# A change to a kernel

A Trainium2 kernel in raw Bass. Each change is traced through the code before it is run; then its result is given, and at the end why.

## The inputs

From the reference program:

~~~python
kernel_name = 'mk_recurrent_d1_jaxref_r8_f4af7a'
~~~

The reference program's inputs, by name, type and shape:

~~~text
L0_attn_x: float32 [4, 256, 512]
L0_attn_wq: float32 [512, 4096]
L0_attn_wk: float32 [512, 1024]
L0_attn_wv: float32 [512, 1024]
L0_attn_wo: float32 [4096, 512]
L0_ffn_w1: int32 [5504, 64]
L0_ffn_s1: float32 [11008]
L0_ffn_w2: int32 [5504, 64]
L0_ffn_s2: float32 [11008]
L0_ffn_w3: int32 [5504, 64]
L0_ffn_s3: float32 [11008]
~~~

## The kernel

This version passes the check below. Parts that the changes do not touch are left out, as marked.

~~~python
from contextlib import ExitStack
from functools import partial
import numpy as np
import concourse.bass as bass
from concourse import mybir
B, SEQ, D = 4, 256, 512
HD, NQ, NKV = 128, 32, 8
GH = NQ // NKV
HALF = HD // 2
F = 1376
GROUP = 64
P = 128
TOK = B * SEQ
NT = TOK // P
DT = D // P
IT = 512
FT = -(-F // P)
FR = F - (FT - 1) * P
PK = DT * P
# ... lines 20 to 26 left out
VH = NKV * HD // 2
VU = 4 * NT // 2
W2R = 6
LOWS = CHUNKS - 1
ALL_Y = NT * NKV
C_COS, C_SIN, C_MASK, C_ID, C_W = 0, SEQ, 2 * SEQ, 2 * SEQ + 4 * P, 2 * SEQ + 5 * P
def build(nc, x, wq, wk, wv, wo, w13, s13, w2, s2, const, shifts, out):
# ... lines 34 to 41 left out
    with ctx:
        def sb(name, shape, dt, at=ctx):
            return at.enter_context(nc.sbuf_tensor(name, shape, dt))
        def sem(name):
            return ctx.enter_context(nc.semaphore(name))
        gate = sb("gate", [P, NT, D], f32)
# ... lines 48 to 50 left out
        ident = cst[:, C_ID:C_ID + P]
        raw = sb("raw", [P, RING, D], f32)
        wih = sb("wih", [P, 5, DT, P], f32r)
        wil = sb("wil", [P, 5, DT, P], f32r)
        xh = sb("xh", [P, DT, TOK], f32r)
        xl = sb("xl", [P, DT, TOK], f32r)
        main = ctx.enter_context(ExitStack())
        ffn = ctx.enter_context(ExitStack())
        W13h = sb("W13h", [P, 2, 2, DT, P], f32r, ffn)
        W13l = sb("W13l", [P, 2, 2, DT, P], f32r, ffn)
# ... lines 61 to 69 left out
        shc = sb("shc", [P, 6], i32, ffn)
        warm = sb("warm", [P, 4], f32, ffn)
        idle = sb("idle", [P, P], f32, ffn)
        stat = sb("stat", [P, NT, 6], f32, ffn)
        mv = sb("mv", [P, NT, 2], f32, ffn)
        std = sb("std", [P, 4, NT], f32, ffn)
        early = ffn.enter_context(ExitStack())
        xn = sb("xn", [P, NT, D], f32, early)
        wvh = sb("wvh", [P, 2, DT, VH], f32r, early)
        wvl = sb("wvl", [P, 2, DT, VH], f32r, early)
# ... lines 80 to 107 left out
        acc = sb("acc", [P, NT, D], f32, main)
        bank = [ctx.enter_context(nc.psum_tensor(f"bank{i}", [P, 512], f32)) for i in range(8)]
        S_B, PJ_B, T_B, O_B = bank[0:2], bank[2:4], bank[4:6], bank[6:8]
# ... lines 111 to 113 left out
        const_in, id_in, shift_in, out_done = sem("const_in"), sem("id_in"), sem("shift_in"), sem("out_done")
        x_in = [sem(f"x_in{i}") for i in range(NT)]
        w13_in = [[sem(f"w13_in{i}{m}") for m in range(2)] for i in range(2)]
        w2_in = [sem(f"w2_in{i}") for i in range(2)]
        raw_in = [sem(f"raw_in{i}") for i in range(RING)]
        stats_done, mv_done, ln_small, std_done = (
            sem("stats_done"), sem("mv_done"), sem("ln_small"), sem("std_done"))
        wvh_done, wvl_first, wvl_done, vu_ps = sem("wvh_done"), sem("wvl_first"), sem("wvl_done"), sem("vu_ps")
        v_even, v_odd = sem("v_even"), sem("v_odd")
        v_kept = [sem(f"v_kept{i}") for i in range(4)]
        v_in = [sem(f"v_in{i}") for i in range(2)]
        xn_first, xT_first, xh_first = sem("xn_first"), sem("xT_first"), sem("xh_first")
        xl_first = sem("xl_first")
        xn_here, xn_done, xT_ps, xh_done, xl_done = sem("xn_here"), sem("xn_done"), sem("xT_ps"), sem("xh_done"), sem("xl_done")
        nib_done, W13_done, W13h_done, W13l_first, W13l_done = (
            sem("nib_done"), sem("W13_done"), sem("W13h_done"), sem("W13l_first"), sem("W13l_done"))
        nib2_done, W2_done, W2h_done, W2l_done = (
            sem("nib2_done"), sem("W2_done"), sem("W2h_done"), sem("W2l_done"))
        warm_set, idle_set = sem("warm_set"), sem("idle_set")
        ab_ps, silu_done, h_done, hh_done, hl_done = (
            sem("ab_ps"), sem("silu_done"), sem("h_done"), sem("hh_done"), sem("hl_done"))
# ... lines 135 to 140 stand in the diff
        vh_done, vl_done, kept = sem("vh_done"), sem("vl_done"), sem("kept")
        pT_ps, ph_done, pl_done = sem("pT_ps"), sem("ph_done"), sem("pl_done")
        o_ps, oh_done, ol_done = sem("o_ps"), sem("oh_done"), sem("ol_done")
        y_ps, acc_done = sem("y_ps"), sem("acc_done")
        wh_done, wl_done, wl_here = sem("wh_done"), sem("wl_done"), sem("wl_here")
        rest_mul, rest_done = sem("rest_mul"), sem("rest_done")
        final, last_final = sem("final"), sem("last_final")
        def wait(eng, s, value):
            if isinstance(value, int) and value <= 0:
                return
            eng.wait_ge(s, value)
# ... lines 152 to 159 stand in the diff
            return [i in tiles for tiles in PARTS].index(True)
        def turn(t, half):
            return 2 * t + half
        def unit(n):
            return 2 * (n // 4) + n % 2, n // 2 % 2
        def raw_use(slot, n):
            return 16 * (n + (2 if slot < 2 * DT else 1))
        W2_AT = [()] + [(t - 1,) for t in range(1, FT - 2)] + [(FT - 3, FT - 2), (FT - 1,)]
        W2_ORDER = [range(NT)] * (FT // 2) + [(0, 1, 2, 3, 7, 6, 4, 5)]
# ... lines 169 to 178 left out
        def spread(ap, *sizes):
            return ap.to_broadcast(list(sizes))
# ... lines 181 to 190 left out
        def _(sp):
            def load_x(i):
                sp.dma_start(xn[:, i, :], x_v[:, i, :]).then_inc(x_in[i], 16)
            def load_wv(half, d):
                s = DT * half + d
                sp.dma_start(raw[:, s, :], wv[d * P:(d + 1) * P, half * VH:(half + 1) * VH]).then_inc(raw_in[s], 16)
            def load13(t, m):
                wait(sp, W13_done, 2 * t + m - 3)
                s = t % 2
                for half in range(2):
                    rows = slice(half * HALF, half * HALF + HALF)
                    sp.dma_start(pk[rows, s, m, :], w13[:, t, m, :]).then_inc(w13_in[s][m], 16)
                    sp.dma_start(sc[rows, s, m, :], s13[half, t, m:m + 1, :].to_broadcast([HALF, PK])) \
                        .then_inc(w13_in[s][m], 16)
            def load2(t):
                wait(sp, W2_done, t - 1)
                sp.dma_start(pk2[:, t % 2, :], w2[t]).then_inc(w2_in[t % 2], 16)
                sp.dma_start(sc2[:, t % 2, :], s2[t]).then_inc(w2_in[t % 2], 16)
            def keep_v(n):
                i, half = unit(n)
                if i % 2:
                    sp.wait_ge(v_odd, n // 2 + n % 2)
                else:
                    sp.wait_ge(v_even, n // 2 + 1)
                sp.dma_start(vals_v[:, i, half * VH:(half + 1) * VH], stage[:, n % 4, :]).then_inc(v_kept[n % 4], 16)
            load_x(0)
            load_wv(0, 0)
            load_wv(0, 1)
            load_x(1)
            load_wv(0, 2)
            load_wv(0, 3)
            for d in range(DT):
# ... lines 223 to 228 stand in the diff
            for n in range(VU // 2):
                keep_v(n)
            load13(2, 0)
            load13(2, 1)
            load2(0)
            for n in range(VU // 2, VU):
                keep_v(n)
            sp.dma_start(cst[:, 0:C_ID], const[:, 0:C_ID]).then_inc(const_in, 16)
            def load_in(slot, g, c):
                src = wk_v[:, :, bass.ds(g * HD, HD)] if c == 0 else \
                    wq_v[:, :, bass.ds(g * (GH * HD) + (c - 1) * HD, HD)]
                sp.dma_start(raw[:, slot, :].rearrange("p (t n) -> p t n", t=DT), src).then_inc(raw_in[slot], 16)
            def load_wo(slot, g, h):
                sp.dma_start(raw[:, slot, :], wo[bass.ds(g * (GH * HD) + h * HD, HD), :]).then_inc(raw_in[slot], 16)
            def load_v(g, bp):
# ... lines 244 to 251 stand in the diff
                load2(t - 2)
                if t == 3:
                    for c in range(5):
                        load_in(c, 0, c)
                    for h in range(GH):
# ... lines 257 to 259 left out
            sp.wait_ge(W2_done, FT)
            sp.wait_ge(hl_done, 2 * FT)
            for i in range(4):
                sp.wait_ge(v_kept[i], 16 * (VU // 4))
            for bp in range(2):
                load_v(0, bp)
            def group_loads(g, last):
                if not (isinstance(g, int) and g == 0):
                    for h in range(GH):
                        if h == 0:
                            sp.wait_ge(wl_here, g)
                        else:
                            wait(sp, wl_done, wo_low(g - 1, h) + 1)
                        load_wo(5 + h, g, h)
                if not last:
                    load_v(g + 1, 0)
                    load_v(g + 1, 1)
                    for c in range(5):
                        wait(sp, wl_done, in_low(g, c) + 1)
                        load_in(c, g + 1, c)
            group_loads(0, False)
            with sp.Fori(1, NKV - 1) as g:
                group_loads(g, False)
            group_loads(NKV - 1, True)
            for t in range(NT):
                if t == 5:
                    sp.wait_ge(wl_here, NKV)
                else:
                    sp.wait_ge(wl_done, (in_low(NKV - 1, t) if t < 5 else wo_low(NKV - 1, t - 5)) + 1)
                sp.dma_start(raw[:, t, :], x_v[:, t, :]).then_inc(raw_in[t], 16)
            for t in range(NT - 1):
                if t < NT - 2:
                    sp.wait_ge(final, t + 1)
                else:
                    sp.wait_ge(last_final, 1)
                sp.dma_start(out_v[:, t, :], gate[:, t, :]).then_inc(out_done, 16)
            for half in range(2):
                cols = slice(half * D // 2, (half + 1) * D // 2)
                sp.wait_ge(last_final, 2 + half)
                sp.dma_start(out_v[:, NT - 1, cols], gate[:, NT - 1, cols]).then_inc(out_done, 16)
            sp.wait_ge(out_done, 16 * (NT + 1))
        @block.gpsimd
        def _(pool):
# ... lines 303 to 307 left out
            def hid_lo(t, half):
                n = turn(t, half)
                pool.wait_ge(hh_done, n + 1)
                cols = slice(half * IT, half * IT + IT)
                nc.gpsimd.tensor_tensor(hl[:, t % 4, cols], act_h[:, n % 2, :], hh[:, t % 4, cols].bitcast(f32),
                                        ALU.subtract).then_inc(hl_done, 1)
            def w2_lo(t):
                pool.wait_ge(W2h_done, t + 1)
                nc.gpsimd.tensor_tensor(W2l[:, w2_slot(t), :], W2[:, t % 2, :], W2h[:, w2_slot(t), :].bitcast(f32),
                                        ALU.subtract).then_inc(W2l_done, 1)
            def wv_lo(half, d):
                s = DT * half + d
                pool.wait_ge(wvh_done, s + 1)
# ... lines 321 to 333 stand in the diff
            def w_lo(w, slot, hi, lo):
                pool.wait_ge(wh_done, w + 1)
                nc.gpsimd.tensor_tensor(lo, raw[:, slot, :], hi.bitcast(f32), ALU.subtract) \
                    .then_inc(wl_here if slot == 5 else wl_done, 1)
            def flat(ap):
                return ap.rearrange("p t n -> p (t n)")
# ... lines 340 to 350 left out
            def sin_part(g, bp, c):
# ... lines 352 to 354 left out
                nc.gpsimd.tensor_tensor(v, v, spread(sin.unsqueeze(1), P, 2, SEQ), ALU.mult).then_inc(sin_done, 1)
# ... lines 356 to 369 left out
            def near(g, bp, b):
                m = spread(keep.unsqueeze(1), P, GH, P)
                for p_, s_, out_ in ((ph, ph_done, ph), (pl, pl_done, pl)):
                    pool.wait_ge(s_, cnt(4, g, bp, 2 * b + 2))
                    wait(pool, o_ps, cnt(4, g, bp, 2 * b))
                    nc.gpsimd.tensor_tensor(out_[:, 2, :].rearrange("p (h n) -> p h n", h=GH),
                                            p_[:, 1, :].bitcast(f32).rearrange("p (h n) -> p h n", h=GH), m,
                                            ALU.mult).then_inc(kept, 1)
            def rest_product(t):
                pool.wait_ge(acc_done, 8 * (NKV - 2) + t + 1)
                pool.wait_ge(gate_done, NT)
                nc.gpsimd.tensor_tensor(acc[:, t, :], acc[:, t, :], gate[:, t, :], ALU.mult).then_inc(rest_mul, 1)
            def rest_sum(t):
                pool.wait_ge(rest_mul, t + 1)
                pool.wait_ge(raw_in[t], raw_use(t, NKV))
                nc.gpsimd.tensor_tensor(acc[:, t, :], acc[:, t, :], raw[:, t, :], ALU.add) \
                    .then_inc(rest_done, 1)
            def add_rest(t):
                pool.wait_ge(acc_done, 8 * (NKV - 1) + t + 1)
                nc.gpsimd.tensor_tensor(gate[:, t, :], gate[:, t, :], acc[:, t, :], ALU.add).then_inc(final, 1)
            def step(g, bp, last):
                ng, nbp = (g, 1) if bp == 0 else (g + 1, 0)
# ... lines 392 to 397 stand in the diff
                        add_rest(t)
                    return
                near(g, bp, 0)
                sin_part(ng, nbp, 0)
                if w:
                    for h in range(1, GH):
                        lo_wo(g, h)
                sin_part(ng, nbp, 1)
                sin_part(ng, nbp, 2)
                sin_part(ng, nbp, 3)
                near(g, bp, 1)
                sin_part(ng, nbp, 4)
# ... lines 410 to 416 stand in the diff
                        lo_in(g + 1, c)
                elif isinstance(g, int) and g == NKV - 2:
                    for t in range(4):
                        rest_product(t)
                        rest_sum(t)
            def group(g, last=False):
# ... lines 423 to 440 left out
        def _(act):
            def root(part):
                act.wait_ge(ln_small, 6 * part + 1)
                cols = slice(PARTS[part][0], PARTS[part][-1] + 1)
                nc.scalar.activation(std[:, 1, cols], std[:, 0, cols], ACT.Sqrt).then_inc(std_done, 1)
            def norm(i):
                act.wait_ge(ln_small, 6 * part_of(i) + 6)
                nc.scalar.activation(xn[:, i, :], xn[:, i, :], ACT.Identity, bias=std[:, 0, i:i + 1],
                                     scale=std[:, 3, i:i + 1]).then_inc(xn_done, 1)
            def x_hi(i):
                act.wait_ge(xT_ps, i + 1)
                nc.scalar.activation(xh[:, :, i * P:(i + 1) * P],
                                     bank[X_B[i]][:, :].rearrange("p (t n) -> p t n", t=DT),
                                     ACT.Copy).then_inc(xh_done, 1)
            def first_x_hi():
                for half, (ready, done) in enumerate(((xT_first, xh_first), (xT_ps, xh_done))):
                    act.wait_ge(ready, 1)
                    nc.scalar.activation(xh[:, 2 * half:2 * half + 2, 0:P],
                                         bank[half][:, half * D // 2:(half + 1) * D // 2].rearrange("p (t n) -> p t n", t=2),
                                         ACT.Copy).then_inc(done, 1)
# ... lines 461 to 466 left out
            def silu(t, half):
# ... lines 468 to 470 left out
                nc.scalar.activation(act_h[:, n % 2, :], bank[2 + 2 * (n % 2)][:, :], ACT.Silu).then_inc(silu_done, 1)
            def hid_hi(t, half):
                n = turn(t, half)
                act.wait_ge(h_done, n + 1)
                wait(act, ffn_ps, NT * (t // 2 - 1))
                nc.scalar.activation(hh[:, t % 4, half * IT:half * IT + IT], act_h[:, n % 2, :],
                                     ACT.Copy).then_inc(hh_done, 1)
            def w2_hi(t):
                act.wait_ge(W2_done, t + 1)
                wait(act, ffn_ps, NT * (t // 2 - W2R // 2 + 1))
                nc.scalar.activation(W2h[:, w2_slot(t), :], W2[:, t % 2, :], ACT.Copy).then_inc(W2h_done, 1)
            def wv_hi(half, d):
                s = DT * half + d
                act.wait_ge(raw_in[s], 16)
                nc.scalar.activation(wvh[:, half, d, :], raw[:, s, :], ACT.Copy).then_inc(wvh_done, 1)
            def v_out(pair, half):
                n = 4 * pair + 2 * half
                act.wait_ge(vu_ps, n + 1)
                wait(act, v_odd, n // 2 - 1)
                wait(act, v_kept[n % 4], 16 * pair)
                nc.scalar.activation(stage[:, n % 4, :], bank[2 + n % 4][:, :], ACT.Copy).then_inc(v_even, 1)
            def w_hi(slot, n, hi):
                act.wait_ge(raw_in[slot], raw_use(slot, n))
                nc.scalar.activation(hi, raw[:, slot, :], ACT.Copy).then_inc(wh_done, 1)
# ... lines 495 to 504 stand in the diff
            first_x_hi()
            wv_hi(0, 2)
            root(1)
            wv_hi(0, 3)
            wv_hi(1, 0)
# ... lines 510 to 580 left out
            def weigh(g, bp, b, h):
                s = 4 * b + h
                act.wait_ge(rinv_done, cnt(8, g, bp, s + 1))
                for i, (c0, c1) in enumerate(((0, P), (P, 2 * P))):
                    m = nc.scalar.activation(probs[:, s, c0:c1], probs[:, s, c0:c1], ACT.Copy,
                                             scale=rinv[:, s, i:i + 1])
                m.then_inc(probs_done, 1)
# ... lines 588 to 605 left out
            act.wait_ge(ffn_ps, 5 * NT)
# ... lines 607 to 652 left out
            def step(g, bp, last):
                ng, nbp = (g, 1) if bp == 0 else (g + 1, 0)
                more = not (last and bp == 1)
                w = bp == 0
                nxt = w and not last
                if not more:
                    p_hi(g, bp, 0, 0)
# ... lines 660 to 667 stand in the diff
                        p_hi(g, bp, 1, r)
                    o_hi(g, bp, 2)
                    o_hi(g, bp, 3)
                    return
                p_hi(g, bp, 0, 0)
                p_hi(g, bp, 0, 1)
# ... lines 674 to 705 left out
                if last:
                    weigh(ng, nbp, 0, 0)
                    weigh(ng, nbp, 0, 1)
                exps(ng, nbp, 0, 2)
                exps(ng, nbp, 0, 3)
                if last:
                    weigh(ng, nbp, 0, 2)
                    weigh(ng, nbp, 0, 3)
# ... lines 714 to 727 left out
        def _(dve):
# ... lines 729 to 731 left out
            def scales(part, between=None):
# ... lines 733 to 739 left out
                nc.vector.tensor_scalar(v, mv[:, first:last, 1], EPS, None, ALU.add).then_inc(ln_small, 1)
# ... lines 741 to 743 left out
                nc.vector.reciprocal(r, r0).then_inc(ln_small, 1)
                dve.wait_ge(ln_small, 6 * part + 2)
                nc.vector.tensor_tensor(t, r, r, ALU.mult).then_inc(ln_small, 1)
                dve.wait_ge(ln_small, 6 * part + 3)
                nc.vector.scalar_tensor_tensor(out=r0, in0=t, scalar=-0.5, in1=v, op0=ALU.mult,
                                               op1=ALU.mult).then_inc(ln_small, 1)
                dve.wait_ge(ln_small, 6 * part + 4)
                nc.vector.scalar_tensor_tensor(out=t, in0=r0, scalar=1.5, in1=r, op0=ALU.add,
                                               op1=ALU.mult).then_inc(ln_small, 1)
                dve.wait_ge(ln_small, 6 * part + 5)
                nc.vector.scalar_tensor_tensor(out=v, in0=mv[:, first:last, 0], scalar=-1.0, in1=t, op0=ALU.mult,
                                               op1=ALU.mult).then_inc(ln_small, 1)
            def norm_here(i):
                dve.wait_ge(ln_small, 6 * part_of(i) + 5)
                nc.vector.tensor_scalar(xn[:, i, :], xn[:, i, :], mv[:, i, 0:1], std[:, 3, i:i + 1],
                                        ALU.subtract, ALU.mult).then_inc(xn_here, 1)
            def first_norm():
                dve.wait_ge(ln_small, 5)
                for half, done in enumerate((xn_first, xn_here)):
                    cols = slice(half * D // 2, (half + 1) * D // 2)
                    nc.vector.tensor_scalar(xn[:, 0, cols], xn[:, 0, cols], mv[:, 0, 0:1], std[:, 3, 0:1],
                                            ALU.subtract, ALU.mult).then_inc(done, 1)
            def first_x_lo():
                for half, (ready, done) in enumerate(((xh_first, xl_first), (xh_done, xl_done))):
                    dve.wait_ge(ready, 1)
                    nc.vector.tensor_tensor(xl[:, 2 * half:2 * half + 2, 0:P],
                                            bank[half][:, half * D // 2:(half + 1) * D // 2].rearrange("p (t n) -> p t n", t=2),
                                            xh[:, 2 * half:2 * half + 2, 0:P].bitcast(f32),
                                            ALU.subtract).then_inc(done, 1)
            def x_lo(i):
                dve.wait_ge(xh_done, i + 1)
                cols = slice(i * P, (i + 1) * P)
                nc.vector.tensor_tensor(xl[:, :, cols], bank[X_B[i]][:, :].rearrange("p (t n) -> p t n", t=DT),
                                        xh[:, :, cols].bitcast(f32), ALU.subtract).then_inc(xl_done, 1)
            def nib13(t, m):
# ... lines 779 to 781 left out
                nc.vector.tensor_scalar(nib[:, m, :], pk[:, s, m, :], shc[:, 4:5], shc[:, 5:6],
                                        ALU.logical_shift_left, ALU.arith_shift_right).then_inc(nib_done, 1)
            def scale13(t, m):
# ... lines 785 to 787 left out
                nc.vector.tensor_tensor(W13[:, m, :], nib[:, m, :], sc[:, t % 2, m, :], ALU.mult).then_inc(W13_done, 1)
# ... lines 789 to 796 left out
            def hid(t, half):
# ... lines 798 to 800 left out
                nc.vector.tensor_tensor(act_h[:, n % 2, :], act_h[:, n % 2, :], bank[3 + 2 * (n % 2)][:, :],
                                        ALU.mult).then_inc(h_done, 1)
            def dequant2(t):
# ... lines 804 to 806 left out
                nc.vector.tensor_tensor(nib2[:, :].rearrange("p (e j) -> p e j", j=4),
                                        pk2[:, s, :].rearrange("p (e j) -> p e j", j=4),
                                        spread(shc[:, 0:4].unsqueeze(1), P, P, 4), ALU.logical_shift_left) \
# ... lines 810 to 815 left out
                nc.vector.tensor_tensor(W2[:, s, :], nib2[:, :], sc2[:, s, :], ALU.mult).then_inc(W2_done, 1)
            def ffn_add(u, tiles=range(NT)):
                for i in tiles:
                    dve.wait_ge(ffn_ps, place(u, i))
                    src = bank[F_B[i % 4]][:, :]
# ... lines 821 to 825 left out
            def wv_lo(half, d):
                s = DT * half + d
                dve.wait_ge(wvh_done, s + 1)
                nc.vector.tensor_tensor(wvl[:, half, d, :], raw[:, s, :], wvh[:, half, d, :].bitcast(f32),
                                        ALU.subtract).then_inc(wvl_done, 1)
            def v_step(pair, half):
                n = 4 * pair + 2 * half + 1
                dve.wait_ge(vu_ps, n + 1)
                dve.wait_ge(v_even, n // 2 + 1)
                wait(dve, v_kept[n % 4], 16 * pair)
                nc.vector.tensor_tensor(stage[:, n % 4, :], bank[2 + n % 4][:, :], stage[:, n % 4 - 1, :],
                                        ALU.subtract).then_inc(v_odd, 1)
            nc.vector.memset(warm[:, :], 1.0).then_inc(warm_set, 1)
            stats(0)
            scales(0)
            first_norm()
# ... lines 842 to 849 stand in the diff
            stats(3)
            scales(2)
            norm_here(2)
            v_step(0, 0)
            stats(4)
            stats(5)
            x_lo(2)
            x_lo(3)
# ... lines 858 to 864 left out
            x_lo(4)
            x_lo(5)
            dve.wait_ge(shift_in, 16)
            dequant13(0, 0)
            x_lo(6)
            x_lo(7)
# ... lines 871 to 878 left out
            for t in range(FT):
# ... lines 880 to 896 left out
                if second_product:
                    ffn_add((t - 3) // 2, range(4, NT))
            def cos_part(g, bp, c):
# ... lines 900 to 903 left out
                nc.vector.tensor_tensor(dst.rearrange("p (b n) -> p b n", b=2),
                                        PJ_B[(5 * bp + c) % 2][:, :].rearrange("p (b n) -> p b n", b=2),
                                        spread(cos.unsqueeze(1), P, 2, SEQ), ALU.mult).then_inc(cos_done, 1)
# ... lines 907 to 914 left out
            def masking(g, bp, b, h0, heads=2):
                wait(dve, pT_ps, cnt(4, g, bp, 2 * b - 2))
                for h in range(h0, h0 + heads):
                    s = 4 * b + h
                    own, both = S_B[s % 2][:, 0:P], S_B[s % 2][:, 2 * P:3 * P]
                    dve.wait_ge(scores_ps, cnt(8, g, bp, s + 1))
                    nc.vector.memset(pace[:, 2 * s:2 * s + 1], 0.0)
                    nc.vector.copy_predicated(both, far.bitcast(i32), S_B[s % 2][:, P:2 * P]).then_inc(merged, 1)
                    dve.wait_ge(merged, cnt(8, g, bp, s + 1))
                    nc.vector.memset(pace[:, 2 * s + 1:2 * s + 2], 0.0)
                    for i, (src, add) in enumerate(((own, causal), (both, plain))):
                        m = nc.vector.tensor_tensor_reduce(
                            out=probs[:, s, i * P:(i + 1) * P], in0=src, in1=add, scale=-SM, scalar=TOP,
                            op0=ALU.add, op1=ALU.min, accum_out=nmx[:, s, i:i + 1])
                    m.then_inc(masked, 1)
            def inverse(g, bp, b, h):
# ... lines 931 to 944 stand in the diff
                                        ALU.subtract).then_inc(pl_done, 1)
            def v_lo(g, bp):
                dve.wait_ge(vh_done, cnt(1, g, bp, 1))
                nc.vector.tensor_tensor(vl[:, bp, :, :], vraw[:, bp, :, :], vh[:, bp, :, :].bitcast(f32),
                                        ALU.subtract).then_inc(vl_done, 1)
            def first_wo_lo(g):
# ... lines 951 to 953 left out
            def o_lo(g, bp, j):
                dve.wait_ge(oh_done, cnt(4, g, bp, j + 1))
                nc.vector.tensor_tensor(ol[:, j].rearrange("p h n -> p (h n)"), O_B[j % 2][:, :],
                                        oh[:, j].rearrange("p h n -> p (h n)").bitcast(f32),
                                        ALU.subtract).then_inc(ol_done, 1)
# ... lines 959 to 966 left out
            def finish(bp, t):
# ... lines 968 to 970 left out
                nc.vector.tensor_tensor(gate[:, n, :], y_bank(NKV - 1, bp, t)[:, :], gate[:, n, :], ALU.mult).then_inc(acc_done, 1)
                if n == NT - 2:
# ... lines 973 to 975 left out
            def finish_last():
                n = NT - 1
                dve.wait_ge(rest_done, NT)
                for half in range(2):
                    dve.wait_ge(y_ps, cnt(4, NKV - 1, 1, 4 + half))
                    cols = slice(half * D // 2, (half + 1) * D // 2)
                    nc.vector.tensor_tensor(gate[:, n, cols], last_bank[half][:, cols], gate[:, n, cols], ALU.mult) \
                        .then_inc(acc_done, 1)
                    dve.wait_ge(acc_done, ALL_Y + half)
                    nc.vector.tensor_tensor(gate[:, n, cols], gate[:, n, cols], acc[:, n, cols], ALU.add) \
# ... lines 986 to 991 left out
            ffn_add(FT // 2 - 1, range(6, NT))
# ... lines 993 to 1006 left out
            both(0, 0, 0, 0)
            def first_step():
                masking(0, 0, 1, 0, 1)
                both(0, 0, 0, 2)
# ... lines 1011 to 1015 left out
                both(0, 0, 1, 0)
# ... lines 1017 to 1020 left out
                o_lo(0, 0, 0)
                o_lo(0, 0, 1)
                both(0, 0, 1, 2)
# ... lines 1024 to 1032 left out
                o_lo(0, 0, 2)
                o_lo(0, 0, 3)
# ... lines 1035 to 1039 left out
                both(0, 1, 0, 0)
                accumulate(0, 0, 2)
                both(0, 1, 0, 2)
                accumulate(0, 0, 3)
            def step(g, bp, last):
                ng, nbp = (g, 1) if bp == 0 else (g + 1, 0)
                more = not (last and bp == 1)
# ... lines 1047 to 1056 stand in the diff
                    finish(1, 0)
                    o_lo(g, bp, 2)
                    o_lo(g, bp, 3)
                    finish(1, 1)
                    finish(1, 2)
                    finish_last()
# ... lines 1063 to 1071 left out
                o_lo(g, bp, 0)
                o_lo(g, bp, 1)
                both(g, bp, 1, 0)
# ... lines 1075 to 1077 left out
                both(g, bp, 1, 2)
# ... lines 1079 to 1093 left out
                o_lo(g, bp, 2)
                o_lo(g, bp, 3)
# ... lines 1096 to 1098 left out
                if last:
                    inverse(ng, nbp, 0, 0)
                    inverse(ng, nbp, 0, 1)
                    finish(0, 1)
                    masking(ng, nbp, 0, 2)
                    inverse(ng, nbp, 0, 2)
                    inverse(ng, nbp, 0, 3)
# ... lines 1106 to 1112 stand in the diff
                both(ng, nbp, 0, 0)
                accumulate(g, bp, 2)
                both(ng, nbp, 0, 2)
                accumulate(g, bp, 3)
            def group(g, last=False):
                step(g, 0, last)
# ... lines 1119 to 1125 left out
        def _(pe):
            def three(out_, pairs, ahead=None):
                n = len(pairs)
                for i, (sh, sl, mh, ml) in enumerate(pairs):
                    if ahead and i in ahead:
                        ahead[i]()
                    nc.tensor.matmul(out_, sh, mh, start=(i == 0), stop=False)
                    nc.tensor.matmul(out_, sh, ml, start=False, stop=False)
                    m = nc.tensor.matmul(out_, sl, mh, start=False, stop=(i == n - 1))
                return m
            def first_x_turn():
                for half, (ready, done) in enumerate(((xn_first, xT_first), (xn_here, xT_ps))):
                    pe.wait_ge(ready, 1)
                    for d in range(2 * half, 2 * half + 2):
                        m = nc.tensor.transpose(bank[half][:, d * P:(d + 1) * P], xn[:, 0, d * P:(d + 1) * P], ident)
                    m.then_inc(done, 1)
            def x_turn(i):
                if i in HERE:
                    pe.wait_ge(xn_here, HERE.index(i) + 1)
# ... lines 1145 to 1147 left out
                for d in range(DT):
                    m = nc.tensor.transpose(bank[X_B[i]][:, d * P:(d + 1) * P], xn[:, i, d * P:(d + 1) * P], ident)
                m.then_inc(xT_ps, 1)
            def w13_mult(t, half, m, ahead=None):
# ... lines 1152 to 1160 left out
                cols = slice(half * IT, half * IT + IT)
                three(bank[2 + 2 * (n % 2) + m][:, :],
                      [(W13h[:, s, m, d, :], W13l[:, s, m, d, :], xh[:, d, cols], xl[:, d, cols])
                       for d in range(DT)], ahead).then_inc(ab_ps, 1)
            def v_high(n, d):
                i, half = unit(n)
                return nc.tensor.matmul(bank[2 + n % 4][:, :], xh[:, d, i * P:(i + 1) * P], wvh[:, half, d, :],
                                        start=(d == 0), stop=False)
            def v_cross(n, d):
                i, half = unit(n)
                return nc.tensor.matmul(bank[2 + n % 4][:, :], xl[:, d, i * P:(i + 1) * P], wvh[:, half, d, :],
                                        start=False, stop=False)
            def v_low(n, d):
                i, half = unit(n)
                return nc.tensor.matmul(bank[2 + n % 4][:, :], xh[:, d, i * P:(i + 1) * P], wvl[:, half, d, :],
                                        start=False, stop=(d == DT - 1))
            def first_high(n, d):
                pe.wait_ge(wvh_done, DT * unit(n)[1] + d + 1)
                v_high(n, d)
            def first_low(n, d):
                half = unit(n)[1]
                if (half, d) in FIRST_LOW:
                    pe.wait_ge(wvl_first, FIRST_LOW.index((half, d)) + 1)
                else:
                    pe.wait_ge(wvl_done, THEN_LOW.index((half, d)) + 1)
                return v_low(n, d)
            def first_units():
# ... lines 1188 to 1193 left out
                v_cross(0, 0)
                v_cross(0, 1)
                first_high(0, 3)
                pe.wait_ge(xl_done, 1)
                v_cross(0, 2)
                v_cross(0, 3)
# ... lines 1200 to 1204 left out
                v_cross(2, 0)
                v_cross(2, 1)
                first_low(0, 2)
                pe.wait_ge(xh_done, 2)
                for d in range(DT):
                    v_high(1, d)
                first_low(0, 3).then_inc(vu_ps, 1)
                pe.wait_ge(xl_done, 2)
                for d in range(DT):
                    v_cross(1, d)
                for d in range(DT):
                    m = v_low(1, d)
                m.then_inc(vu_ps, 1)
                first_high(2, 2)
                first_high(2, 3)
                v_cross(2, 2)
                v_cross(2, 3)
                for d in range(DT):
                    m = first_low(2, d)
                m.then_inc(vu_ps, 1)
            def v_unit(n, ahead=None):
                i, half = unit(n)
                if n >= 4:
# ... lines 1228 to 1244 stand in the diff
            def w13_tile(t):
                for half in range(2):
                    for m in range(2):
                        w13_mult(t, half, m)
            def w2_mult(u, pair, tiles=range(NT)):
                pe.wait_ge(W2l_done, 2 * u + len(pair))
                pe.wait_ge(hl_done, 4 * u + 2 * len(pair))
                for i in tiles:
                    wait(pe, ffn_read, 8 * u + (i - 3))
                    cols = slice(i * P, (i + 1) * P)
                    three(bank[F_B[i % 4]][:, :],
                          [(hh[:, (2 * u + e) % 4, cols], hl[:, (2 * u + e) % 4, cols], W2h[:, w2_slot(2 * u + e), :],
# ... lines 1257 to 1259 left out
            pe.wait_ge(id_in, 16)
# ... lines 1261 to 1280 left out
            def project(g, bp, c, ahead=None):
# ... lines 1282 to 1284 left out
                cols = slice(bp * IT, bp * IT + IT)
                three(PJ_B[(5 * bp + c) % 2][:, :],
                      [(wih[:, c, d, :], wil[:, c, d, :], xh[:, d, cols], xl[:, d, cols])
                       for d in range(DT)], ahead).then_inc(proj_ps, 1)
            def scores(g, bp, b, h):
                s = 4 * b + h
                if b == 0:
                    pe.wait_ge(rope_done, cnt(5, g, bp, h + 2))
                wait(pe, masked, cnt(8, g, bp, s - 1))
                c = b * SEQ
                nc.tensor.matmul(S_B[s % 2][:, 0:P], q[:, h, c:c + P], k[:, bp, c:c + P], start=True, stop=True)
                if b == 0:
# ... lines 1297 to 1309 stand in the diff
            def attend(g, bp, b, end=False):
                pe.wait_ge(vl_done, cnt(1, g, bp, 1))
                for t in range(2):
                    j = 2 * b + t
                    if b == 1:
                        pe.wait_ge(ol_done, cnt(4, g, bp, t + 1))
                    if b == 0 and t == 0:
                        wait(pe, acc_done, cnt(4, g, bp, -1 if end else 0))
                    elif b == 1 and t == 1 and not end:
# ... lines 1319 to 1332 left out
            def out_project(g, bp, t, ahead=None):
# ... lines 1334 to 1339 left out
                three(y_bank(g, bp, t)[:, :], [(oh[:, t, h, :], ol[:, t, h, :], woh[:, h, :], wol[:, h, :])
                                               for h in range(GH)], ahead).then_inc(y_ps, 1)
            def end_project(bp, t):
# ... lines 1343 to 1346 left out
                three(y_bank(NKV - 1, bp, t)[:, :], [(oh[:, t, h, :], ol[:, t, h, :], woh[:, h, :], wol[:, h, :])
                                                     for h in range(GH)]).then_inc(y_ps, 1)
            def last_project():
                pe.wait_ge(ol_done, cnt(4, NKV - 1, 1, 4))
                pe.wait_ge(masked, cnt(8, NKV - 1, 1, 8))
                for half in range(2):
                    cols = slice(half * D // 2, (half + 1) * D // 2)
                    three(last_bank[half][:, cols], [(oh[:, 3, h, :], ol[:, 3, h, :], woh[:, h, cols], wol[:, h, cols])
# ... lines 1355 to 1358 left out
            w2_mult(FT // 2 - 1, (0, 1), range(4, NT))
# ... lines 1360 to 1372 left out
            def first_step():
                def turned():
                    p_turn(0, 0, 0, 0)
                    p_turn(0, 0, 0, 1)
# ... lines 1377 to 1380 left out
                pe.wait_ge(ffn_read, 6 * NT)
# ... lines 1382 to 1386 left out
                project(0, 1, 4, {1: lambda: p_turn(0, 0, 1, 0), 2: lambda: p_turn(0, 0, 1, 1)})
# ... lines 1388 to 1393 left out
                out_project(0, 0, 2)
                out_project(0, 0, 3)
            def step(g, bp, last):
                ng, nbp = (g, 1) if bp == 0 else (g + 1, 0)
                p_turn(g, bp, 0, 0)
                p_turn(g, bp, 0, 1)
# ... lines 1400 to 1407 stand in the diff
                    end_project(bp, 2)
                    last_project()
                    return
                project(ng, nbp, 0)
                scores(g, bp, 1, 0)
                scores(g, bp, 1, 1)
# ... lines 1414 to 1420 left out
                project(ng, nbp, 4, {1: lambda: p_turn(g, bp, 1, 0), 2: lambda: p_turn(g, bp, 1, 1)})
# ... lines 1422 to 1445 left out
def constants():
# ... lines 1447 to 1455 left out
    c[:, C_ID:C_ID + P] = np.eye(P)
    return c
def laid13(ws, ss):
    w = np.zeros((HALF, FT, 2, DT, P), np.int32)
    s = np.zeros((2, FT, 2, DT, P), np.float32)
    for m in range(2):
        wm, sm = ws[m].reshape(F, DT, HALF).transpose(2, 1, 0), ss[m].reshape(F, DT, 2).transpose(2, 1, 0)
# ... lines 1463 to 1475 left out
    half = np.concatenate([np.where(np.arange(P)[:, None] < HALF, 24, 28), np.full((P, 1), 28)], axis=1)
    return np.concatenate([np.where(first, 24, 28), half], axis=1).astype(np.int32)
def kernel(**inputs):
# ... lines 1479 to 1487 left out
    for name, a in [(n, own["L0_attn_" + n]) for n in ("x", "wq", "wk", "wv", "wo")] + [
            ("w13", w13), ("s13", s13), ("w2", w2), ("s2", s2), ("constants", constants()),
            ("shifts", shift_counts())]:
# ... lines 1491 to 1497 left out
~~~

## The check

Each version is built for the chip and then run in the instruction-level simulator with its race detector on. The run must end, and the outputs must be finite and agree with the reference within bounds. A version can fail by a data race, a semaphore race, a deadlock, NaN or inf, wrong values, a read of memory that it has not written, or a refusal by the build. The simulator fills memory that was never written with NaN and refuses most reads of bytes that still belong to an earlier tile. The race detector takes semaphore waits and drains, with what follows from them, as order. Queue order serves between TensorE's matmuls and transposes, except in the row-tile case below; on another engine it does not order a compute instruction's write after an earlier compute instruction's read, whatever the distance. It also counts as data races, when nothing orders them, two engines on one PSUM bank and 32-partition quadrant, reads included; two matmuls from different row tiles of one tiling mode into one bank and quadrant; and two Pool instructions in which different Q7 cores both read or both write the same 16 partitions, the cores being counted from each operand's start partition. A wait on an engine's compute instruction covers its earlier compute instructions. Most reads of SBUF or PSUM bytes last written under another tensor's name are refused, padding included.

## Change 1, to the kernel above

~~~diff
--- before.py
+++ after.py
@@ -135,6 +135,7 @@
         ffn_ps, ffn_read, gate_done = sem("ffn_ps"), sem("ffn_read"), sem("gate_done")
         scores_ps, merged, masked, exp_done, rinv_done, probs_done = (
             sem("scores_ps"), sem("merged"), sem("masked"), sem("exp_done"), sem("rinv_done"), sem("probs_done"))
+        probs_last = sem("probs_last")
         proj_ps, cos_done, swapped, sin_done, rope_done = (
             sem("proj_ps"), sem("cos_done"), sem("swapped"), sem("sin_done"), sem("rope_done"))
         khq_done, klq_done = sem("khq_done"), sem("klq_done")
@@ -152,8 +153,8 @@
         def cnt(per, g, bp, c):
             return 2 * per * g + (per * bp + c)
         PARTS = ((0,), (1,), (2, 3), (4, 5, 6, 7))
-        FIRST_LOW = ((0, 0), (0, 1), (0, 2), (0, 3), (1, 1))
-        THEN_LOW = ((1, 0), (1, 2), (1, 3))
+        FIRST_LOW = ((0, 0), (0, 1))
+        THEN_LOW = ((0, 2), (0, 3), (1, 0), (1, 1), (1, 2), (1, 3))
         HERE = (0, 1, 2, 4, 6)
         THERE = (3, 5, 7)
         def part_of(i):
@@ -223,6 +224,7 @@
                 load_wv(1, d)
             for i in range(2, NT):
                 load_x(i)
+            sp.dma_start(shc[:, :], shifts).then_inc(shift_in, 16)
             for t in range(2):
                 for m in range(2):
                     load13(t, m)
@@ -244,8 +246,8 @@
                 wait(sp, vl_done, cnt(1, g, bp, -1))
                 sp.dma_start(vraw[:, bp, :, :], vals_v[:, bp * (IT // P):(bp + 1) * (IT // P), bass.ds(g * HD, HD)]) \
                     .then_inc(v_in[bp], 16)
-            sp.wait_ge(wvl_first, 5)
-            sp.wait_ge(wvl_done, 3)
+            sp.wait_ge(wvl_first, 2)
+            sp.wait_ge(wvl_done, 6)
             for t in range(3, FT):
                 for m in range(2):
                     load13(t, m)
@@ -321,13 +323,9 @@
                 nc.gpsimd.tensor_tensor(wvl[:, half, d, :], raw[:, s, :], wvh[:, half, d, :].bitcast(f32),
                                         ALU.subtract).then_inc(wvl_first, 1)
             nc.gpsimd.memset(idle[:, :], 0.0).then_inc(idle_set, 1)
-            pool.wait_ge(ln_small, 6)
+            pool.wait_ge(xn_here, 1)
             wv_lo(0, 0)
             wv_lo(0, 1)
-            pool.wait_ge(ln_small, 12)
-            wv_lo(0, 2)
-            wv_lo(0, 3)
-            wv_lo(1, 1)
             for t in range(2):
                 for m in range(2):
                     w13_first(t, m)
@@ -392,6 +390,8 @@
                 w = bp == 0
                 if last and bp == 1:
                     near(g, bp, 0)
+                    for t in range(6, NT):
+                        rest_sum(t)
                     add_rest(0)
                     near(g, bp, 1)
                     for t in range(1, NT - 2):
@@ -410,7 +410,7 @@
                 if last:
                     for t in range(4, NT):
                         rest_product(t)
-                    for t in range(4, NT):
+                    for t in range(4, 6):
                         rest_sum(t)
                 elif w:
                     for c in range(5):
@@ -495,10 +495,9 @@
             def hi_in(g, c):
                 wait(act, proj_ps, cnt(5, g, -1, c + 1))
                 w_hi(c, g, wih[:, c].rearrange("p t n -> p (t n)"))
-            act.dma_start(shc[:, :], shifts).then_inc(shift_in, 16)
-            act.dma_start(ident, const[:, C_ID:C_ID + P]).then_inc(id_in, 16)
             act.wait_ge(warm_set, 1)
             nc.scalar.activation(warm[:, 1:2], warm[:, 0:1], ACT.Sqrt)
+            act.dma_start(ident, const[:, C_ID:C_ID + P]).then_inc(id_in, 16)
             root(0)
             wv_hi(0, 0)
             wv_hi(0, 1)
@@ -660,8 +659,8 @@
                     p_hi(g, bp, 0, 1)
                     exps(g, bp, 1, 2)
                     exps(g, bp, 1, 3)
-                    weigh(g, bp, 1, 2)
-                    weigh(g, bp, 1, 3)
+                    weigh(g, bp, 1, 0)
+                    weigh(g, bp, 1, 1)
                     o_hi(g, bp, 0)
                     o_hi(g, bp, 1)
                     for r in range(2):
@@ -842,8 +841,11 @@
             stats(1)
             scales(1, first_x_lo)
             norm_here(1)
+            wv_lo(0, 2)
+            wv_lo(0, 3)
+            x_lo(1)
             wv_lo(1, 0)
-            x_lo(1)
+            wv_lo(1, 1)
             wv_lo(1, 2)
             wv_lo(1, 3)
             stats(2)
@@ -931,14 +933,14 @@
                 s = 4 * b + h
                 dve.wait_ge(exp_done, cnt(8, g, bp, s + 1))
                 nc.vector.reciprocal(rinv[:, s, :], rsum[:, s, :]).then_inc(rinv_done, 1)
-            def both(g, bp, b, h0):
+            def both(g, bp, b, h0, done=probs_done):
                 s = 4 * b + h0
                 dve.wait_ge(exp_done, cnt(8, g, bp, s + 2))
                 nc.vector.reciprocal(rinv[:, s:s + 2, :], rsum[:, s:s + 2, :]).then_inc(rinv_done, 2)
                 dve.wait_ge(rinv_done, cnt(8, g, bp, s + 2))
                 v = probs[:, s:s + 2, :].rearrange("p h (t n) -> p (h t) n", t=2)
                 w = rinv[:, s:s + 2, :].rearrange("p h t -> p (h t)").unsqueeze(2)
-                nc.vector.tensor_tensor(v, v, spread(w, P, 4, P), ALU.mult).then_inc(probs_done, 2)
+                nc.vector.tensor_tensor(v, v, spread(w, P, 4, P), ALU.mult).then_inc(done, 2)
             def p_lo(g, bp, b, r):
                 dve.wait_ge(ph_done, cnt(4, g, bp, 2 * b + r + 1))
                 nc.vector.tensor_tensor(pl[:, r, :], T_B[r][:, :], ph[:, r, :].bitcast(f32),
@@ -1047,10 +1049,9 @@
                 if not more:
                     p_lo(g, bp, 0, 0)
                     p_lo(g, bp, 0, 1)
+                    both(g, bp, 1, 2, probs_last)
+                    o_lo(g, bp, 0)
                     finish(0, 3)
-                    inverse(g, bp, 1, 2)
-                    inverse(g, bp, 1, 3)
-                    o_lo(g, bp, 0)
                     o_lo(g, bp, 1)
                     p_lo(g, bp, 1, 0)
                     p_lo(g, bp, 1, 1)
@@ -1106,7 +1107,8 @@
                     masking(ng, nbp, 1, 0)
                     finish(0, 2)
                     masking(ng, nbp, 1, 2)
-                    both(ng, nbp, 1, 0)
+                    inverse(ng, nbp, 1, 0)
+                    inverse(ng, nbp, 1, 1)
                     return
                 accumulate(g, bp, 1)
                 masking(ng, nbp, 0, 2)
@@ -1228,17 +1230,11 @@
                     pe.wait_ge(v_odd if n % 2 else v_even, 2 * (n // 4) + half - 1)
                 if half == 0:
                     pe.wait_ge(xh_done, i + 1)
-                for d in range(DT):
-                    v_high(n, d)
-                if ahead:
-                    ahead()
                 if half == 0:
                     pe.wait_ge(xl_done, i + 1)
-                for d in range(DT):
-                    v_cross(n, d)
-                for d in range(DT):
-                    m = v_low(n, d)
-                m.then_inc(vu_ps, 1)
+                cols = slice(i * P, (i + 1) * P)
+                three(bank[2 + n % 4][:, :], [(xh[:, d, cols], xl[:, d, cols], wvh[:, half, d, :], wvl[:, half, d, :])
+                                              for d in range(DT)], {1: ahead} if ahead else None).then_inc(vu_ps, 1)
             def keep_busy(n):
                 for _ in range(n):
                     nc.tensor.matmul(bank[5][:, 0:P], idle[:, :], idle[:, :], start=True, stop=True)
@@ -1297,13 +1293,16 @@
                     pe.wait_ge(klq_done, cnt(5, g, bp, h + 2))
                 three(S_B[s % 2][:, P:3 * P], [(qh[:, h, b, :], ql[:, h, b, :], kh[:, bp, c:c + SEQ],
                                                 kl[:, bp, c:c + SEQ])]).then_inc(scores_ps, 1)
-            def p_turn(g, bp, b, r):
+            def p_turn(g, bp, b, r, end=False):
                 if r == 0:
                     pe.wait_ge(probs_done, cnt(8, g, bp, 4 * b + 2))
                 wait(pe, pl_done, cnt(4, g, bp, 2 * b + r - 1))
                 for h in range(GH):
                     if r == 0 and h == 2:
-                        pe.wait_ge(probs_done, cnt(8, g, bp, 4 * b + 4))
+                        if end:
+                            pe.wait_ge(probs_last, 2)
+                        else:
+                            pe.wait_ge(probs_done, cnt(8, g, bp, 4 * b + 4))
                     i = nc.tensor.transpose(T_B[r][:, h * P:(h + 1) * P],
                                             probs[:, 4 * b + h, r * P:(r + 1) * P], ident)
                 i.then_inc(pT_ps, 1)
@@ -1400,8 +1399,8 @@
                 if last and bp == 1:
                     end_project(0, 3)
                     attend(g, bp, 0, True)
-                    p_turn(g, bp, 1, 0)
-                    p_turn(g, bp, 1, 1)
+                    p_turn(g, bp, 1, 0, True)
+                    p_turn(g, bp, 1, 1, True)
                     end_project(bp, 0)
                     attend(g, bp, 1, True)
                     end_project(bp, 1)
~~~

### Trace

1. The diff in order.
- New semaphore `probs_last`.
- `FIRST_LOW` shrinks to (0,0),(0,1). `THEN_LOW` grows to six pieces.
- The `shc` load moves from ACT to SP, after the x loads.
- SP waits for `wvl_first` 2 and `wvl_done` 6.
- Pool waits on `xn_here` 1 instead of `ln_small` 6 and 12, and drops three `wv_lo` pieces.
- Pool `rest_sum(6)` and `rest_sum(7)` move into the last step, after `near(g, bp, 0)`.
- ACT issues the `ident` load after the warm activation.
- ACT's last step weighs slots 4,5 instead of 6,7.
- DVE takes wv pieces (0,2),(0,3),(1,1), with `x_lo(1)` between.
- `both` gets a `done` argument. The last step runs `both(..., 1, 2, probs_last)`, then `o_lo(0)`, then `finish(0, 3)`. The step before it uses two `inverse` calls.
- PE `v_unit` uses `three`, with the `xl_done` wait before all matmuls.
- `p_turn` gets `end`, with a wait on `probs_last` 2.

2. Do the wvl counts match their pieces? DVE issues (0,2),(0,3),(1,0),(1,1),(1,2),(1,3), each adding one to `wvl_done`. `THEN_LOW.index` + 1 gives 1..6 in that order. Pool gives (0,0),(0,1), or `wvl_first` 1 and 2. `first_low(0, 2)` waits for 1, `first_low(0, 3)` for 2, and `first_low(2, 3)` for 6. `v_low(1, d)` uses half 0 only and follows `first_low(0, 3)`. Later units follow unit 2. Every wvl read has its write behind a wait.

3. Are the raw slots safe from the later loads? SP waits for 2 and 6 before the `t == 3` `load_in`. That covers the Pool and DVE readers. ACT's raw reads precede `wvh_done`, which those readers waited for. Closed by `sp.wait_ge(wvl_done, 6)`.

4. Can DVE stall before `x_lo(1)`? `wv_lo(0, 3)` needs `wvh_done` 4. ACT reaches it after `wv_hi(0, 0)`, `wv_hi(0, 1)`, `first_x_hi()`, `wv_hi(0, 2)` and `root(1)`. `root(1)` needs `ln_small` 7, given by `scales(1, ...)`, earlier on DVE. `first_x_hi` needs the PE transposes of `first_norm`, earlier too. `norm_here(1)` also precedes the moved pieces, so `x_turn(1)` does not depend on them. No cycle here.

5. Pool's removed waits on `ln_small` guarded no operand of `wv_lo`: it reads raw and wvh under `wvh_done`. `xn_here` reaches 1 from the second half of `first_norm`, and only DVE increments it. The body of `w13_first` is left out.

6. `shc` has `shift_in` at 16 from one DMA, and DVE holds `dve.wait_ge(shift_in, 16)` before `dequant13(0, 0)`. SP issues it with no wait in front that needs `shc`. `ident` still signals `id_in`, and PE waits `pe.wait_ge(id_in, 16)`; the `warm_set` ahead of it is DVE's first instruction.

7. `v_unit`: `three` starts with `start=(i == 0)` on xh·wvh, then xh·wvl and xl·wvh. The same twelve products go into one 256-column output, stopped once. Order changes rounding only. `{1: ahead}` is called as `ahead[i]()`, which suits it. The hook already ran inside an open accumulation group, so its transposes into another bank are nothing new; the `X_B` values are left out.

8. Can the earlier `xl_done` wait deadlock with the hook? Unit 4 has i=2 and needs `xl_done` 3. `x_lo(2)` follows `v_step(0, 0)`, which needs `vu_ps` 2 and `v_even` 1, both from the first units and ACT's copy. `v_unit` already waited for `xh_done` before its own hook, so `x_hi(2)` does not need a hook of unit 4. Unit 5 needs `x_lo(3)`, next in line. Units 8, 9 need `x_lo(4)`, `x_lo(5)`; DVE lines 858-864 lie before them unseen. Units 12, 13 need `x_lo(6)`, `x_lo(7)`, after `dequant13(0, 0)`, which takes loaded weights. The printed lines show no dependence on the unit's own hook.

9. Softmax tail, g=7, bp=1. Base is cnt(8,7,1,0)=120. The four `weigh` calls of b=0 bring `probs_done` to 124. `inverse` for slots 4,5 brings `rinv_done` to 125 and 126; `weigh(1, 0)` and `weigh(1, 1)` wait for exactly those and bring `probs_done` to 126. `p_turn(..., 1, 0, True)` waits for 126. `both(..., 1, 2)` waits for `exp_done` 128, adds 2 to `rinv_done` for 128, waits for it, then adds 2 to `probs_last`. At h=2 PE waits for `probs_last` 2; r=1 follows on the same queue. No printed wait asks for `probs_done` 128. In this step ACT alone increments `probs_done` and DVE alone `probs_last`, so no wait can be met by the wrong increment.

10. Are probs and rinv ordered between ACT and DVE? DVE's product writes slots 6,7, which ACT wrote before `exp_done` 128. ACT's `weigh` touches slots 4,5, with rinv behind `rinv_done`. The slots are disjoint. `both` reads only SBUF: rsum, probs and a spread rinv, all starting at partition 0, so the operands are legal.

11. Could `both` wait for ever? ACT does `p_hi` 0 and 1, then `exps(1, 2)` and `exps(1, 3)`. Their masks come from `masking(ng, nbp, 1, 2)` in the previous DVE step. None needs `finish(0, 3)`.

12. `o_lo(0)` now precedes `finish(0, 3)`. It needs `oh_done`, hence `attend(g, bp, 0, True)`, whose t=0 wait is `acc_done` cnt(4,7,1,-1)=59. The 56 earlier and `finish(0, 0..2)` give 59, so there is no cycle. But `ol_done` 57+4=61 used to cover `finish(0, 3)` and no longer does. Who relied on that? `end_project(1, 0)` and `attend(1)` t=0. The latter writes `O_B[0]`, read by `o_lo(0)` itself. `end_project(1, 0)` would matter only if `y_bank` gave it the bank of (0,3); `y_bank` and lines 1343-1346 are left out. Later projections need `ol_done` from `o_lo(1)`, still behind `finish(0, 3)`.

13. The moved `rest_sum(6)`, `rest_sum(7)`: `rest_mul` 7 and 8 are given in the preceding Pool step. `near(7, 1, 0)` before them needs only `ph_done`, `pl_done` and an older `o_ps`. `finish_last` waits for `rest_done` 8. `finish(1, 2)` also uses acc[6]. Its printed part shows no such wait, but both sums precede `near(7, 1, 1)` on Pool, and its `kept` should feed `attend(1)`, then `y_ps`; the `kept` wait itself is left out. No Pool `add_rest` covers tiles 6 or 7. If `finish(1, 0)` waits for all sums, Pool still gets there without it.

14. The printed lines give no failure. The riskiest new access is `finish(0, 3)`'s bank read after `ol_done` 61 has let PE move on, which rests on unseen bank choices. The riskiest one visible is PE's transpose of slots 6,7, closed by `pe.wait_ge(probs_last, 2)`. The forecast is a pass, with a PSUM data race at the tail as the main alternative.

Verdict before the run: it passes the check (chance of passing: 77 in 100).

### Result

The version passed the check.

## Why change 1 passed

A near version failed with a semaphore race:

~~~text
SemaphoreRace: PE (I-6104) waits for semaphore $176 probs_done >= 126, which can be met by Activation (I-1968) (incremented it to 125), Activation (I-1971) (incremented it to 126) and also by DVE (I-3430) (incremented it to 128): on hardware the wait may pass after either.
~~~

From that version to this one:

~~~diff
--- before.py
+++ after.py
@@ -136,4 +136,5 @@
         scores_ps, merged, masked, exp_done, rinv_done, probs_done = (
             sem("scores_ps"), sem("merged"), sem("masked"), sem("exp_done"), sem("rinv_done"), sem("probs_done"))
+        probs_last = sem("probs_last")
         proj_ps, cos_done, swapped, sin_done, rope_done = (
             sem("proj_ps"), sem("cos_done"), sem("swapped"), sem("sin_done"), sem("rope_done"))
@@ -933,5 +934,5 @@
                 dve.wait_ge(exp_done, cnt(8, g, bp, s + 1))
                 nc.vector.reciprocal(rinv[:, s, :], rsum[:, s, :]).then_inc(rinv_done, 1)
-            def both(g, bp, b, h0):
+            def both(g, bp, b, h0, done=probs_done):
                 s = 4 * b + h0
                 dve.wait_ge(exp_done, cnt(8, g, bp, s + 2))
@@ -940,5 +941,5 @@
                 v = probs[:, s:s + 2, :].rearrange("p h (t n) -> p (h t) n", t=2)
                 w = rinv[:, s:s + 2, :].rearrange("p h t -> p (h t)").unsqueeze(2)
-                nc.vector.tensor_tensor(v, v, spread(w, P, 4, P), ALU.mult).then_inc(probs_done, 2)
+                nc.vector.tensor_tensor(v, v, spread(w, P, 4, P), ALU.mult).then_inc(done, 2)
             def p_lo(g, bp, b, r):
                 dve.wait_ge(ph_done, cnt(4, g, bp, 2 * b + r + 1))
@@ -1049,5 +1050,5 @@
                     p_lo(g, bp, 0, 0)
                     p_lo(g, bp, 0, 1)
-                    both(g, bp, 1, 2)
+                    both(g, bp, 1, 2, probs_last)
                     o_lo(g, bp, 0)
                     finish(0, 3)
@@ -1293,5 +1294,5 @@
                 three(S_B[s % 2][:, P:3 * P], [(qh[:, h, b, :], ql[:, h, b, :], kh[:, bp, c:c + SEQ],
                                                 kl[:, bp, c:c + SEQ])]).then_inc(scores_ps, 1)
-            def p_turn(g, bp, b, r):
+            def p_turn(g, bp, b, r, end=False):
                 if r == 0:
                     pe.wait_ge(probs_done, cnt(8, g, bp, 4 * b + 2))
@@ -1299,5 +1300,8 @@
                 for h in range(GH):
                     if r == 0 and h == 2:
-                        pe.wait_ge(probs_done, cnt(8, g, bp, 4 * b + 4))
+                        if end:
+                            pe.wait_ge(probs_last, 2)
+                        else:
+                            pe.wait_ge(probs_done, cnt(8, g, bp, 4 * b + 4))
                     i = nc.tensor.transpose(T_B[r][:, h * P:(h + 1) * P],
                                             probs[:, 4 * b + h, r * P:(r + 1) * P], ident)
@@ -1396,6 +1400,6 @@
                     end_project(0, 3)
                     attend(g, bp, 0, True)
-                    p_turn(g, bp, 1, 0)
-                    p_turn(g, bp, 1, 1)
+                    p_turn(g, bp, 1, 0, True)
+                    p_turn(g, bp, 1, 1, True)
                     end_project(bp, 0)
                     attend(g, bp, 1, True)
~~~

The easiest place to break was the last softmax step, g=7, bp=1, where ACT normalises slots 4 and 5 and DVE normalises 6 and 7. ACT runs `exps(g, bp, 1, 2)` and `exps(g, bp, 1, 3)` before `weigh(g, bp, 1, 0)` and `weigh(g, bp, 1, 1)`. DVE's `both` waits for `exp_done` 128 and `rinv_done` 128. Neither says that those `weigh` calls have finished.

In the near version `both` added 2 to `probs_done`. With the counter at 124, DVE's increment alone could reach 126, the value PE awaits before it transposes slot 4. The message names that wait and its rivals: ACT to 125 and 126, DVE to 128 in the simulated order. PE could then have read slots 4 and 5 unweighed (not run).

Here `both(g, bp, 1, 2, probs_last)` takes DVE off that counter. `probs_done` 126 can come only from the two `weigh` calls, and `pe.wait_ge(probs_last, 2)` guards the transposes of slots 6 and 7. `p_turn(g, bp, 1, 1, True)` follows on the same queue. The deciding rule, that a wait must not be met by different unordered increments, comes from the message; the check's text only lists a semaphore race as a failure. The simulator's pass does not settle the chip.

The trace in hindsight. The forecast was right. Step 9 decided it: `probs_done` goes from 124 to 126 by ACT alone, and `probs_last` is DVE's alone. It did not spell out that `exps` precedes `weigh` on ACT, which leaves DVE's increment unordered with those of the two `weigh` calls.

Step 7 is false in "one 256-column output": `VH = NKV * HD // 2` is 8*128//2 = 512 columns, the full width of a `[P, 512]` bank. The conclusion there does not depend on it.

Step 4 asked about a stall before `x_lo(1)`, and the ACT lines that this needs, up to `wv_hi(0, 3)`, are printed; the PE lines that call `first_x_turn()` are left out, so its "No cycle here" rested partly on those. Steps 8, 12 and 13 named some of their unseen lines. The pass settles, for the simulator, the doubts about `y_bank` after the earlier `o_lo(g, bp, 0)` and about acc[6] in `finish(1, 2)`.

To carry over. When normalisation of some slots moves to another engine, check whether both engines increment the counter that a third engine awaits. If the increment that the wait does not count is large enough to stand in for one that it counts, and is ordered neither after those it counts nor after the wait, the smaller count can be met by the wrong engine, and a separate semaphore per engine removes that.
